# A change to a kernel

A Trainium2 kernel in raw Bass. Each change is traced through the code before it is run; then its result is given, and at the end why.

## The inputs

From the reference program:

~~~python
kernel_name = 'mk_audio_tower_d2_tok_audfeat512_r4_609c74'
~~~

The reference program's inputs, by name, type and shape:

~~~text
x: float32 [8, 64, 750]
L0_tok_W_proj: float32 [128, 64]
L0_tok_b_proj: float32 [128]
L0_tok_W_dw: float32 [128, 3]
L0_tok_b_dw: float32 [128]
L0_tok_W_pw: float32 [128, 128]
L0_tok_b_pw: float32 [128]
L0_tok_gamma: float32 [128]
L0_tok_beta: float32 [128]
L0_attn_fw_W_in: float32 [512, 128]
L0_attn_fw_conv_w: float32 [256, 4]
L0_attn_fw_conv_b: float32 [256]
L0_attn_fw_W_xproj: float32 [64, 256]
L0_attn_fw_W_dt: float32 [256, 32]
L0_attn_fw_b_dt: float32 [256]
L0_attn_fw_A_log: float32 [256, 16]
L0_attn_fw_D_skip: float32 [256]
L0_attn_fw_W_out: float32 [128, 256]
L0_attn_bw_W_in: float32 [512, 128]
L0_attn_bw_conv_w: float32 [256, 4]
L0_attn_bw_conv_b: float32 [256]
L0_attn_bw_W_xproj: float32 [64, 256]
L0_attn_bw_W_dt: float32 [256, 32]
L0_attn_bw_b_dt: float32 [256]
L0_attn_bw_A_log: float32 [256, 16]
L0_attn_bw_D_skip: float32 [256]
L0_attn_bw_W_out: float32 [128, 256]
L0_attn_ln_g: float32 [128]
L0_attn_ln_b: float32 [128]
L0_ffn_Wr: float32 [128, 8]
L0_ffn_br: float32 [8]
L0_ffn_W1: float32 [8, 128, 512]
L0_ffn_b1: float32 [8, 512]
L0_ffn_W2: float32 [8, 512, 128]
L0_ffn_b2: float32 [8, 128]
L1_attn_w_qkv: float32 [128, 1536]
L1_attn_w_gates: float32 [128, 8]
L1_attn_b_gates: float32 [8]
L1_attn_w_out: float32 [512, 128]
L1_attn_b_out: float32 [128]
L1_ffn_ln_g: float32 [128]
L1_ffn_ln_b: float32 [128]
L1_ffn_w_r: float32 [8, 128]
L1_ffn_b_r: float32 [8]
L1_ffn_W1: float32 [8, 128, 512]
L1_ffn_b1: float32 [8, 512]
L1_ffn_W2: float32 [8, 512, 128]
L1_ffn_b2: float32 [8, 128]
~~~

## The kernel

This version passes the check below. Parts that the changes do not touch are left out, as marked.

~~~python
from contextlib import ExitStack
import concourse.bass as bass
from concourse import mybir
ALU = mybir.AluOpType
ACT = mybir.ActivationFunctionType
AX_X = mybir.AxisListType.X
F32 = mybir.dt.float32
F32R = mybir.dt.float32r
U32 = mybir.dt.uint32
B, C_IN, L, D = 8, 64, 750, 128
T, NT = 125, 6
H = L // 2
D_INNER, D_STATE, D_CONV, DT_RANK = 256, 16, 4, 32
E, HID = 8, 512
HEADS, DH = 8, 64
EPS = 1e-5
class Mem:
# ... lines 18 to 20 left out
    def sb(self, name, shape, dt=F32):
        return self.ctx.enter_context(self.nc.sbuf_tensor(f"{self.stage}_{name}", shape, dt))
    def ps(self, name, shape=(128, 2, 512)):
        return self.ctx.enter_context(self.nc.psum_tensor(f"{self.stage}_{name}", list(shape), F32))
    def sem(self, name):
        self.sems.append(self.ctx.enter_context(self.nc.semaphore(f"{self.stage}_{name}")))
        return self.sems[-1]
# ... lines 28 to 33 left out
        self.nc.all_engine_barrier()
def chain(eng, sem, base):
    count = [0]
    def step(ins):
        count[0] += 1
        ins.then_inc(sem, 1)
# ... lines 40 to 48 stand in the diff
def col(ap):
    return ap.rearrange("(p a) -> p a", a=1)
def rows(ap, n):
    return ap.rearrange("(a c) -> a c", a=1).to_broadcast([n, ap.shape[0]])
def backward(ap):
    n = ap.shape[-1]
    return bass.AP(ap.tensor, ap.offset + n - 1, [list(ap.ap[0]), [-1, n]])
def halves(ps):
    return ps[:, :, 0:H]
def split(ap):
    return ap.rearrange("p (a c) -> p a c", a=2)
def tiles3(ps):
    return ps[0:T, :, 0:3 * D]
# ... lines 62 to 67 left out
def ln_stats(nc, x, stats, mv, var_eps, step, spare):
    for k in range(NT):
        ins = nc.vector.bn_stats(stats[:, k], x[:, k])
        if k == NT - 1:
            step(ins)
    nc.vector.memset(spare, 0.0)
    for k in range(NT):
        ins = nc.vector.bn_aggr(mv[:, k], stats[:, k])
        if k == NT - 1:
            step(ins)
    return nc.vector.tensor_scalar(var_eps, mv[:, :, 1], EPS, None, ALU.add)
def ln_apply(nc, out, x, mv, rstd):
    for k in range(NT):
        ins = nc.vector.tensor_scalar(out[:, k], x[:, k], mv[:, k, 0:1], rstd[:, k:k + 1], ALU.subtract, ALU.mult)
    return ins
def stage_tok(nc, a, xln_s, res0_s):
    with ExitStack() as ctx:
# ... lines 85 to 95 left out
        xt = m.sb("xt", [T, 2, NT, D])
        h0 = m.sb("h0", [T, 2, NT, D])
        xn = m.sb("xn", [T, 2, NT, D])
        res = m.sb("res", [T, 2, NT, D])
        fwd, bwd = m.sb("fwd", [D, 2, L]), m.sb("bwd", [D, 2, L])
        stats = m.sb("stats", [T, 2, 2, NT, 6])
        mv = m.sb("mv", [T, 2, 2, NT, 2])
        var_eps, rstd = m.sb("var_eps", [T, 2, 2, NT]), m.sb("rstd", [T, 2, 2, NT])
        pa = [m.ps(f"pa{s}") for s in range(2)]
        pb = [m.ps(f"pb{s}") for s in range(2)]
# ... lines 106 to 108 left out
        pw_done, act_ready, turned, xt_ready = m.sem("pw_done"), m.sem("act_ready"), m.sem("turned"), m.sem("xt_ready")
        var_ready, rstd_ready, xn_ready = m.sem("var_ready"), m.sem("rstd_ready"), m.sem("xn_ready")
        res_ready, turned_back, out_ready = m.sem("res_ready"), m.sem("turned_back"), m.sem("out_ready")
        dve_step, stored = m.sem("dve_step"), m.sem("stored")
# ... lines 113 to 128 left out
        def _(pe):
            pe.wait_ge(w_loaded, 16 * N_W)
            pe.wait_ge(ident_made, 2)
            for i in in_pairs(pe):
                for s in range(2):
                    pe.wait_ge(x_loaded[s], 16 * i + 16)
                    if later(i):
                        pe.wait_ge(xt_ready, 2 * i)
# ... lines 137 to 148 left out
                for s in range(2):
# ... lines 150 to 153 left out
                    last.then_inc(turned, 1)
                for s in range(2):
                    pe.wait_ge(xn_ready, 4 * i + 2 + s + 1)
# ... lines 157 to 159 left out
                    last.then_inc(turned_back, 1)
        @block.scalar
        def _(act_e):
            act_e.wait_ge(w_loaded, 16 * N_W)
            act_e.wait_ge(consts_set, 3)
            for i in in_pairs(act_e):
# ... lines 166 to 171 left out
                for s in range(2):
                    act_e.wait_ge(pw_done, 2 * i + s + 1)
                    if later(i):
                        act_e.wait_ge(turned, 2 * i)
                    nc.scalar.activation(split(act[:, s]), halves(pb[s]), ACT.Silu,
                                         bias=vec[:, 5:6]).then_inc(act_ready, 1)
                for s in range(2):
                    act_e.wait_ge(turned, 2 * i + s + 1)
                    if later(i):
                        act_e.wait_ge(xn_ready, 4 * i)
                    nc.scalar.activation(xt[:, s].rearrange("p (a k) c -> p a (k c)", a=2), tiles3(pa[s]),
                                         ACT.Copy).then_inc(xt_ready, 1)
                for s in range(2):
                    act_e.wait_ge(turned_back, 2 * i + s + 1)
                    if later(i):
                        act_e.wait_ge(stored, 96 * i)
                    nc.scalar.activation(split(fwd[:, s]), halves(pb[s]), ACT.Copy).then_inc(out_ready, 1)
                    act_e.wait_ge(out_ready, 4 * i + 2 * s + 1)
                    nc.scalar.activation(bwd[:, s], backward(fwd[:, s]), ACT.Copy).then_inc(out_ready, 1)
                for s in range(2):
                    act_e.wait_ge(res_ready, 2 * i + s + 1)
                    act_e.dma_start(res0_s[2 * i + s].rearrange("(k p) c -> p k c", p=T), res[:, s]).then_inc(stored, 16)
                    act_e.wait_ge(out_ready, 4 * i + 2 * s + 2)
                    act_e.dma_start(xln_s[4 * i + 2 * s], fwd[:, s]).then_inc(stored, 16)
                    act_e.dma_start(xln_s[4 * i + 2 * s + 1], bwd[:, s]).then_inc(stored, 16)
            act_e.wait_ge(stored, 48 * B)
        @block.vector
        def _(dve):
# ... lines 200 to 204 left out
            for i in in_pairs(dve):
# ... lines 206 to 216 left out
                for s in range(2):
                    dve.wait_ge(xt_ready, 2 * i + s + 1)
                    ln_stats(nc, xt[:, s], stats[:, s, 0], mv[:, s, 0], var_eps[:, s, 0], step, spare[:]).then_inc(var_ready, 1)
                for s in range(2):
                    dve.wait_ge(rstd_ready, 4 * i + s + 1)
                    ln_apply(nc, h0[:, s], xt[:, s], mv[:, s, 0], rstd[:, s, 0]).then_inc(xn_ready, 1)
                    dve.wait_ge(xn_ready, 4 * i + s + 1)
                    step(nc.vector.tensor_tensor(h0[:, s], h0[:, s], gamma[:].unsqueeze(1).to_broadcast([T, NT, D]), ALU.mult))
                    step(nc.vector.tensor_tensor(h0[:, s], h0[:, s], beta[:].unsqueeze(1).to_broadcast([T, NT, D]), ALU.add))
                for s in range(2):
                    ln_stats(nc, h0[:, s], stats[:, s, 1], mv[:, s, 1], var_eps[:, s, 1], step, spare[:]).then_inc(var_ready, 1)
                for s in range(2):
                    dve.wait_ge(rstd_ready, 4 * i + 2 + s + 1)
                    if later(i):
                        dve.wait_ge(turned_back, 2 * i)
                    ln_apply(nc, xn[:, s], h0[:, s], mv[:, s, 1], rstd[:, s, 1]).then_inc(xn_ready, 1)
# ... lines 233 to 246 left out
def stage_mamba(nc, a, xln_s, brow_s, mix_s):
    NG = 2
    UNITS = 2 * D_STATE * NG
# ... lines 250 to 255 left out
    PRO, PER = 14, 16
    with ExitStack() as ctx:
# ... lines 258 to 281 left out
        da, cb, py, pj = m.ps("da"), m.ps("cb"), m.ps("py"), m.ps("pj")
# ... lines 283 to 292 left out
        stored = [m.sem(f"stored{k}") for k in range(2)]
        N_W = 2 * 7
        SOFT = 3 * NG
# ... lines 296 to 355 left out
        def _(pe):
# ... lines 357 to 364 left out
            def proj_in(base, par, e, x):
# ... lines 366 to 370 left out
                if t < NG:
                    ins = nc.tensor.matmul(out, w_tap[:, e, k, t * 128:(t + 1) * 128], xs[:, e, g * H + k:g * H + k + H],
                                           start=(k == 0), stop=(k == D_CONV - 1))
                else:
                    ins = nc.tensor.matmul(out, w_in[:, e, t * 128:(t + 1) * 128],
# ... lines 376 to 449 left out
        def _(act):
# ... lines 451 to 467 left out
            def ev_x(n, par, g):
                act.wait_ge(pj_done, n + 1)
                nc.scalar.activation(xp[:, g * H:(g + 1) * H], pj[0:X_ROWS, par, 0:H], ACT.Copy).then_inc(pj_read, 1)
# ... lines 471 to 474 left out
            def soft(f, c, i, read):
                count = SOFT * f + 3 * c
# ... lines 477 to 479 left out
                elif i == 1:
                    act.wait_ge(soft_step, count + 1)
                    nc.scalar.activation(lt[:, c], lt[:, c], ACT.Exp, scale=-1.0).then_inc(soft_step, 1)
                else:
                    act.wait_ge(soft_step, count + 2)
                    nc.scalar.activation(lt[:, c], lt[:, c], ACT.Ln, bias=1.0).then_inc(soft_step, 1)
            def ev_out(n, par, s, k):
                act.wait_ge(pj_done, n + 1)
                if not (isinstance(s, int) and s == 0):
                    act.wait_ge(stored[k], 16 * s)
                nc.scalar.activation(ost[:, k], bank(par), ACT.Copy).then_inc(pj_read, 1)
                act.wait_ge(pj_read, n + 1)
                act.dma_start(mix_s[s][:, k * H:(k + 1) * H], ost[:, k]).then_inc(stored[k], 16)
# ... lines 493 to 543 left out
            for k in range(2):
                act.wait_ge(stored[k], 16 * SEQS)
# ... lines 546 to 570 left out
        def _(dve):
# ... lines 572 to 607 left out
            def turn(q, d, first, more):
# ... lines 609 to 615 left out
                if more:
                    at(45, lambda: split_bc(f, e, uses(q) + XP[1] + 1))
                    for c, slots in enumerate(((55, 56), (62, 63))):
                        for part, slot in enumerate(slots):
                            at(slot, lambda c=c, part=part: finish_dt(f, e, c, part))
# ... lines 621 to 628 left out
                for j in range(UNITS):
                    k, n, c = unit(j)
                    for step in steps.get(j, []):
# ... lines 632 to 638 left out
                        times_c(j - 1)
                times_c(UNITS - 1)
                if not more:
                    finish_y(q, d, 1)
            run(dve, turn)
# ... lines 644 to 670 stand in the diff
        turned_back, xT_ready, res_ready = m.sem("turned_back"), m.sem("xT_ready"), m.sem("res_ready")
        dve_step, stored = m.sem("dve_step"), m.sem("stored")
        N_W = 2 * (mixed is not None or affine is not None)
        def tiles(ap):
            return ap.rearrange("(k p) c -> p k c", p=T)
        block = m.block()
        @block.sync
        def _(sp):
            if mixed is not None:
                sp.dma_start(gamma[:], rows(a["attn_ln_g"], T)).then_inc(w_loaded, 16)
                sp.dma_start(beta[:], rows(a["attn_ln_b"], T)).then_inc(w_loaded, 16)
# ... lines 682 to 751 stand in the diff
            nc.vector.memset(mhalf[:], -0.5).then_inc(consts_set, 1)
            if N_W:
# ... lines 754 to 807 stand in the diff
    UNITS, LAG = E * J, 3
    W = H + 1
    LO = 32
    p = stage + "_"
    with ExitStack() as ctx:
# ... lines 813 to 821 left out
        xT, xr = m.sb("xT", [D, L]), m.sb("xr", [D, 2, 2, L], F32R)
# ... lines 823 to 842 left out
        wTr_ready, dve_step = m.sem("wTr_ready"), m.sem("dve_step")
        up_done, raw_ready, scaled_ready = m.sem("up_done"), m.sem("raw_ready"), m.sem("scaled_ready")
        hi_ready, lo_ready, down_done = m.sem("hi_ready"), m.sem("lo_ready"), m.sem("down_done")
        y_read, res_done, stored = m.sem("y_read"), m.sem("res_done"), m.sem("stored")
        N_S = 4
        USES = (("b", 1, 1), ("b", 2, 5), ("y", 0, 7), ("b", 3, 9), ("l", 0, 11), ("b", 4, 13), ("b", 5, 17),
                ("t", 0, 19), ("b", 6, 21), ("t", 1, 23), ("b", 7, 25), ("b", 0, 29))
        PRO, PER = 4, len(USES)
# ... lines 851 to 867 left out
        def _(sp):
            def tiles(ap):
                return ap.rearrange("(k p) c -> p k c", p=T)
            def load_x(s):
                sp.dma_start(xT[:], xT_s[s]).then_inc(x_loaded, 16)
            def load_res(s, par):
                sp.dma_start(res[:, par], tiles(res_s[s])).then_inc(res_loaded[par], 16)
            def store(s, par, count):
                sp.wait_ge(res_done, count)
                sp.dma_start(tiles(out[s]), res[:, par]).then_inc(stored, 16)
# ... lines 878 to 884 left out
            def turn(q, par, first, more):
# ... lines 886 to 890 left out
                if more:
                    if not first:
                        sp.wait_ge(stored, 16 * q)
# ... lines 894 to 896 left out
            sp.wait_ge(stored, 16 * B)
        @block.tensor
        def _(pe):
# ... lines 900 to 930 left out
            def turn(q, par, first, more):
# ... lines 932 to 960 left out
                for u in range(UNITS):
# ... lines 962 to 964 left out
                    if u in steps:
                        kind, k, n = steps[u]
# ... lines 967 to 980 left out
        def _(act):
            act.wait_ge(s_loaded, 16 * N_S)
            def split_w(e):
                for src, dst, sem in ((w1, w1r, w1_loaded), (w2, w2r, w2_loaded)):
                    act.wait_ge(sem[e], 16)
                    nc.scalar.activation(dst[:, 0, e], src[:, e], ACT.Copy).then_inc(whi_ready, 1)
# ... lines 987 to 1053 left out
        def _(dve):
# ... lines 1055 to 1067 left out
            def pick_experts(s, n, step):
# ... lines 1069 to 1074 left out
                for k in range(NT):
                    ins = nc.vector.max(best[:, k], lg[:, k])
                step(ins)
                nc.vector.memset(placef[:], 0.0)
                for k in range(NT):
                    ins = nc.vector.max_index(place[:, k], best[:, k], lg[:, k])
# ... lines 1081 to 1111 left out
            def read_y(s):
                dve.wait_ge(down_done, UNITS * (s + 1))
                nc.vector.tensor_copy(split(yT[:]), two(y)).then_inc(y_read, 1)
# ... lines 1115 to 1127 left out
            def turn(q, par, first, more):
# ... lines 1129 to 1151 left out
                for u in range(UNITS):
                    e = u // J
                    if u % J == 0:
                        dve.wait_ge(sm_read, (spread_at[e] if e else (3 if first else PRO - 2 + PER * q)) + 1)
# ... lines 1156 to 1170 left out
def stage_attn(nc, a, xT_s, h_in, h_out):
    UNITS, LAG = HEADS * NT, 3
# ... lines 1173 to 1175 left out
    with ExitStack() as ctx:
# ... lines 1177 to 1183 left out
        xT = m.sb("xT", [D, L])
# ... lines 1185 to 1204 left out
        inverted, scaled, gs_ready, turned = m.sem("inverted"), m.sem("scaled"), m.sem("gs_ready"), m.sem("turned")
# ... lines 1206 to 1210 left out
        res_step, stored = m.sem("res_step"), m.sem("stored")
        N_W = 7
        PRO, PER = 23, 51
        GATES = 46
        def pp_at(q, hd, j, more):
            if not more:
                return PRO + PER * q + 4 * hd + j
            return PRO + PER * q + (7 * hd + j if hd < 7 else 47 + j)
        def act_at(q, hd, j, more):
            if not more:
                return PRO - 1 + (PER - 1) * q + 4 * hd + j
            return PRO - 1 + (PER - 1) * q + (7 * hd + j if hd < 7 else 46 + j)
        PO = 22
        def po_at(q, at):
            return 14 + PO * (q - 1) + at
        def turns(turn):
            def run(eng):
                turn(0, 0, True, True)
                with eng.Fori(0, (B - 2) // 2) as i:
                    turn(2 * i + 1, 1, False, True)
# ... lines 1231 to 1255 stand in the diff
                    project(3 * k + part, 3 * k + part, 0, 0, k, part)
# ... lines 1257 to 1272 stand in the diff
        block = m.block()
        @block.sync
        def _(sp):
            for dst, src in ((w_qkv[:], a["w_qkv"]), (w_g[:], a["w_gates"]), (b_g[:], rows(a["b_gates"], T)),
                             (w_o[:], a["w_out2"]), (b_o[:], rows(a["b_out"], T)),
                             (cos[:], a["rope_cos"]), (sin[:], a["rope_sin"])):
                sp.dma_start(dst, src).then_inc(w_loaded, 16)
            sp.dma_start(xT[:], xT_s[0]).then_inc(x_loaded, 16)
            def rows_of(h, b):
                return h[b].rearrange("(k p) c -> p k c", p=T)
            def next_x(b):
                sp.wait_ge(gt_ready, b)
                sp.dma_start(xT[:], xT_s[b]).then_inc(x_loaded, 16)
            def store(b):
                sp.wait_ge(res_step, 2 * b + 2)
                sp.dma_start(rows_of(h_out, b), res[:]).then_inc(stored, 16)
            sp.dma_start(res[:], rows_of(h_in, 0)).then_inc(res_loaded, 16)
            next_x(1)
            with sp.Fori(0, B - 2) as i:
                next_x(i + 2)
                store(i)
                sp.wait_ge(stored, 16 * i + 16)
                sp.dma_start(res[:], rows_of(h_in, i + 1)).then_inc(res_loaded, 16)
            store(B - 2)
            sp.wait_ge(stored, 16 * (B - 1))
            sp.dma_start(res[:], rows_of(h_in, B - 1)).then_inc(res_loaded, 16)
            store(B - 1)
            sp.wait_ge(stored, 16 * B)
        @block.tensor
        def _(pe):
# ... lines 1303 to 1305 left out
            def turn_head(n, na, q, hd, nh, par, g, qk):
                if g == 0 and qk == 0 and nh == 0:
                    pe.wait_ge(roped_ready, 2 * NT * (q + 2))
                pe.wait_ge(pp_free, n)
                for k in range(3):
                    pair = roped[:, par, 3 * g + k, qk, nh // 2 * 2:nh // 2 * 2 + 2].rearrange("p h c -> p (h c)")
                    last = nc.tensor.transpose(pp[:, k * T:(k + 1) * T], pair, ident[0:T, 0:T])
                last.then_inc(pp_done, 1)
            def project(n, na, b, par, k, part):
                if k == 0 and part == 0:
                    pe.wait_ge(x_loaded, 16 * b + 16)
                pe.wait_ge(pp_free, n)
                nc.tensor.matmul(pp[0:T, :], xT[:, k * T:(k + 1) * T], w_qkv[:, part], start=True,
                                 stop=True).then_inc(pp_done, 1)
            def gates(n, b, par):
                pe.wait_ge(pp_free, n)
                for k in range(NT):
                    last = nc.tensor.matmul(pp[0:T, k * HEADS:(k + 1) * HEADS], xT[:, k * T:(k + 1) * T], w_g[:],
                                            start=True, stop=True)
                last.then_inc(pp_done, 1)
            prologue(turn_head, project, gates)
            def turn(q, par, first, more):
                steps = plan(q, par, more, turn_head, project, gates)
                def scores(u):
                    hd, k = u // NT, u % NT
                    if k == 0:
                        pe.wait_ge(pp_free, (pp_at(q, hd - 1, 3, more) if hd else PRO + PER * q - 1) + 1)
# ... lines 1333 to 1340 left out
                def turn_probs(u):
                    pe.wait_ge(scaled, UNITS * q + u + 1)
                    for g in range(2):
# ... lines 1344 to 1348 left out
                        last.then_inc(turned, 1)
                def times_v(gi, at):
                    hd, vp = gi // 2 % HEADS, par if gi >= 0 else 1 - par
                    pe.wait_ge(lo_ready, 2 * (UNITS * q + 3 * gi + 3))
                    pe.wait_ge(po_free, at)
                    for jk in range(NT):
                        for p, part in enumerate((phi, plo)):
                            last = nc.tensor.matmul(po[:, 0:W], v[:, vp, jk, hd], part[:, gi % 2, jk],
                                                    start=(jk == 0 and p == 0), stop=(jk == NT - 1 and p == 1))
                    last.then_inc(po_done, 1)
                def out_tile(k, at):
                    pe.wait_ge(po_free, at)
                    for hd in range(HEADS):
                        last = nc.tensor.matmul(po[0:T, 0:D], oT[:, hd, k * T:(k + 1) * T], w_o[:, hd],
                                                start=(hd == 0), stop=(hd == HEADS - 1))
                    last.then_inc(po_done, 1)
                pe_slots(q, first, more, scores, turn_probs, times_v, out_tile, steps)
# ... lines 1366 to 1382 stand in the diff
        def _(act):
            act.wait_ge(w_loaded, 16 * N_W)
            act.wait_ge(pads, 2)
            def turn_head(n, na, q, hd, nh, par, g, qk):
                act.wait_ge(pp_done, n + 1)
                if not (isinstance(q, int) and q < 0):
                    act.wait_ge(scored, UNITS * q + NT * hd)
                own, other = rows_of_head(nh)
                at = slice(g * H, (g + 1) * H)
                if qk == 0:
                    nc.scalar.activation(q2[own, nh % 2, at], pp[own, 0:H], ACT.Copy).then_inc(pp_act, 1)
                else:
                    nc.scalar.activation(khh[own, nh % 2, at], pp[own, 0:H], ACT.Copy)
                    nc.scalar.activation(khh[other, nh % 2, at], pp[own, 0:H], ACT.Copy).then_inc(pp_act, 1)
            def project(n, na, b, par, k, part):
                act.wait_ge(pp_done, n + 1)
                if part < 2:
                    if not (isinstance(b, int) and b == 0 and k == 0):
                        act.wait_ge(roped_ready, 2 * (NT * b + k) - 1 + part)
                    nc.scalar.activation(raw[:, part].rearrange("p h c -> p (h c)"), pp[0:T, :], ACT.Copy).then_inc(pp_act, 1)
                    act.wait_ge(pp_act, na + 1)
                    act.sem_inc(pp_free, 1)
                else:
                    if not (isinstance(b, int) and b < 2):
                        act.wait_ge(pv_done, GROUPS * (b - 1))
                    nc.scalar.activation(v[:, par, k, :, 0:DH], pp[0:T, :].rearrange("p (h c) -> p h c", h=HEADS),
                                         ACT.Copy).then_inc(pp_act, 1)
            def gates(n, b, par):
                act.wait_ge(gt_ready, b + 1)
                nc.scalar.activation(ge[:], gt[:], ACT.Exp, scale=-1.0).then_inc(ge_ready, 1)
            prologue(turn_head, project, gates)
            def turn(q, par, first, more):
                steps = plan(q, par, more, turn_head, project, gates)
                def hi(u):
                    U = UNITS * q + u
                    for g in range(2):
                        act.wait_ge(turned, 2 * U + g + 1)
                        if u % 3 == 0 and g == 0 and not (first and u < 6):
                            act.wait_ge(pv_done, GROUPS * q + u // 3 - 1)
                        nc.scalar.activation(phi[:, u // 3 % 2, 3 * g:3 * g + 3, u % 3 * T:(u % 3 + 1) * T],
                                             pt[0:T, g, 0:3 * T].rearrange("p (k t) -> p k t", k=3),
                                             ACT.Copy).then_inc(hi_ready, 1)
                def exp(u):
                    U = UNITS * q + u
                    act.wait_ge(negated, U + 1)
                    if not (first and u < 3):
                        act.wait_ge(turned, 2 * U - 4)
                    src = bass.AP(sc[u % 2], 0, [[1024, T], [513, 2], [1, H]])
                    nc.scalar.activation(split(pr[:, u % 3]), src, ACT.Exp, bias=nm[:, u % 4:u % 4 + 1], scale=SCALE,
                                         accum_out=rs[:, u % 4:u % 4 + 1]).then_inc(exped, 1)
                def evac(kind, x, at):
                    act.wait_ge(po_done, at + 1)
                    if kind == "v":
                        hd, g = x // 2 % HEADS, x % 2
                        nc.scalar.activation(oT[:, hd, g * H:(g + 1) * H], po[:, 0:H], ACT.Copy).then_inc(pv_done, 1)
                        act.wait_ge(pv_done, GROUPS * q + x + 1)
                    else:
                        if x == 0 and not (isinstance(q, int) and q == 1):
                            act.wait_ge(stored, 16 * (q - 1))
                        nc.scalar.activation(ob[:, x], po[0:T, 0:D], ACT.Copy).then_inc(out_evac, 1)
# ... lines 1443 to 1460 stand in the diff
                                if x == 0:
                                    act.wait_ge(stored, 16 * q)
                                act.wait_ge(po_done, at + 1)
                                nc.scalar.activation(ob[:, x], po[0:T, 0:D], ACT.Copy).then_inc(out_evac, 1)
                                act.wait_ge(out_evac, NT * q + x + 1)
# ... lines 1466 to 1468 left out
        def _(dve):
            for part in (phi, plo):
                nc.vector.memset(part[:, :, :, H:W].bitcast(F32), 0.0).then_inc(pads, 1)
            dve.wait_ge(w_loaded, 16 * N_W)
            def turn_head(n, na, q, hd, nh, par, g, qk):
                dve.wait_ge(pp_act, na + 1)
                own, other = rows_of_head(nh)
                at = slice(g * H, (g + 1) * H)
                if qk == 0:
                    nc.vector.tensor_tensor(q2[other, nh % 2, at], pp[own, 0:H], q2[own, nh % 2, at],
                                            ALU.subtract).then_inc(pp_free, 1)
                else:
                    nc.vector.tensor_tensor(kll[other, nh % 2, at], pp[own, 0:H], khh[own, nh % 2, at], ALU.subtract)
                    nc.vector.tensor_tensor(kll[own, nh % 2, at], pp[own, 0:H], khh[own, nh % 2, at],
                                            ALU.subtract).then_inc(pp_free, 1)
            def project(n, na, b, par, k, part):
                if part == 2:
                    dve.wait_ge(pp_act, na + 1)
                    nc.vector.tensor_tensor(v[:, par, k, :, DH:2 * DH], pp[0:T, :].rearrange("p (h c) -> p h c", h=HEADS),
                                            v[:, par, k, :, 0:DH], ALU.subtract).then_inc(pp_free, 1)
            def gates(n, b, par):
                dve.wait_ge(pp_done, n + 1)
                nc.vector.tensor_tensor(gt[:], pp[0:T, 0:NT * HEADS].rearrange("p (k h) -> p k h", k=NT),
                                        b_g[:].unsqueeze(1).to_broadcast([T, NT, HEADS]), ALU.add).then_inc(gt_ready, 1)
                dve.wait_ge(gt_ready, b + 1)
                dve.sem_inc(pp_free, 1)
                dve.wait_ge(ge_ready, b + 1)
                nc.vector.tensor_scalar(ge[:], ge[:], 1.0, None, ALU.add).then_inc(gate_step, 1)
                dve.wait_ge(gate_step, b + 1)
                nc.vector.reciprocal(gate[:, par], ge[:]).then_inc(gate_ready, 1)
            prologue(turn_head, project, gates)
            def turn(q, par, first, more):
                steps = plan(q, par, more, turn_head, project, gates)
# ... lines 1502 to 1515 left out
                for u in range(UNITS):
                    U = UNITS * q + u
                    c = u % 4
                    dve.wait_ge(scored, U + 1)
                    src = bass.AP(sc[u % 2], 0, [[1024, T], [513, 2], [1, H]])
                    nc.vector.tensor_reduce(mx[:, c:c + 1], src, mybir.AxisListType.XY, ALU.max).then_inc(maxed, 1)
                    if not first or u >= 1:
# ... lines 1523 to 1532 stand in the diff
                        lo(u - LAG)
            turns(turn)(dve)
        @block.gpsimd
        def _(pool):
            make_identity(nc, pool, ident, ident_made)
            pool.wait_ge(w_loaded, 16 * N_W)
            OPS = 4
            def rope(b, par, k, part, third):
# ... lines 1541 to 1543 left out
                wide = [T, HEADS, 2, DH // 4]
                c = cos[:, k].unsqueeze(1).unsqueeze(1).to_broadcast(wide)
                s = sin[:, k].unsqueeze(1).unsqueeze(1).to_broadcast(wide)
                x1, x2 = quarters(raw[:, part, :, 0:DH // 2]), quarters(raw[:, part, :, DH // 2:])
                out = roped[:, par, k, part]
                base = 2 * OPS * n + OPS * part + 2 * third
                if third == 0:
                    pool.wait_ge(pp_act, raw_count(b, k, part))
# ... lines 1552 to 1557 left out
                ins = nc.gpsimd.tensor_tensor(dst, dst, tmp[:], op)
                ins.then_inc(rope_step, 1)
# ... lines 1560 to 1562 left out
            def raw_count(b, k, part):
                if isinstance(b, int) and b == 0:
                    return 3 * k + part + 1
                return act_at(b - 1, k, 4 + part, True) + 1
            for k in range(NT):
                for part in range(2):
                    for third in range(2):
                        rope(0, 0, k, part, third)
# ... lines 1571 to 1578 left out
            def turn(q, par, first, more):
                if first:
                    pool.wait_ge(gate_ready, 1)
                def scale(u):
                    U = UNITS * q + u
                    hd, k, c = u // NT % HEADS, u % NT, u % 4
                    pool.wait_ge(inverted, U + 1)
                    gp = par if u >= 0 else 1 - par
                    nc.gpsimd.tensor_tensor(gs[:, c:c + 1], ri[:, c:c + 1], gate[:, gp, k, hd:hd + 1], ALU.mult).then_inc(gs_ready, 1)
                    pool.wait_ge(gs_ready, U + 1)
                    nc.gpsimd.tensor_tensor(pr[:, u % 3], pr[:, u % 3], gs[:, c:c + 1].to_broadcast([T, L]), ALU.mult).then_inc(scaled, 1)
                for u in range(UNITS):
                    if not first or u >= 1:
# ... lines 1592 to 1598 stand in the diff
                        if 0 <= k < NT and off < 4:
                            rope(q + 1, 1 - par, k, off // 2, off % 2)
                if not more:
                    scale(UNITS - 1)
                    finish(q)
            turns(turn)(pool)
FF = ("Wr", "br", "W1", "b1", "W2", "b2")
def layout(inp):
# ... lines 1607 to 1624 left out
    w = inp["L1_attn_w_qkv"].reshape(D, 3, HEADS, DH // 2, 2)
# ... lines 1626 to 1644 left out
def build(nc, a, out):
    def scratch(name, *shape):
        return nc.dram_tensor(name, shape, F32, kind="Internal").ap()
    xln, mix, brow = scratch("xln", 2 * B, D, L), scratch("mix", 2 * B, D, L), scratch("brow", 2, D_STATE, L)
    xT = [scratch(f"xT{i}", B, D, L) for i in range(3)]
# ... lines 1650 to 1671 left out
~~~

## The check

Each version is built for the chip and then run in the instruction-level simulator with its race detector on. The run must end, and the outputs must be finite and agree with the reference within bounds. A version can fail by a data race, a semaphore race, a deadlock, NaN or inf, wrong values, a read of memory that it has not written, or a refusal by the build. The simulator fills memory that was never written with NaN and refuses most reads of bytes that still belong to an earlier tile. The race detector takes semaphore waits and drains, with what follows from them, as order. Queue order serves between TensorE's matmuls and transposes, except in the row-tile case below; on another engine it does not order a compute instruction's write after an earlier compute instruction's read, whatever the distance. It also counts as data races, when nothing orders them, two engines on one PSUM bank and 32-partition quadrant, reads included; two matmuls from different row tiles of one tiling mode into one bank and quadrant; and two Pool instructions in which different Q7 cores both read or both write the same 16 partitions, the cores being counted from each operand's start partition. A wait on an engine's compute instruction covers its earlier compute instructions. Most reads of SBUF or PSUM bytes last written under another tensor's name are refused, padding included.

## Change 1, to the kernel above

~~~diff
--- before.py
+++ after.py
@@ -40,9 +40,9 @@
         eng.wait_ge(sem, base + count[0])
     step.count = count
     return step
-def in_pairs(eng):
+def in_pairs(eng, n=2):
     yield 0
-    with eng.Fori(1, B // 2) as i:
+    with eng.Fori(1, B // n) as i:
         yield i
 def later(i):
     return not isinstance(i, int)
@@ -644,27 +644,28 @@
 def stage_norm(nc, a, stage, h_in, xT_s, res_s, mixed=None, affine=None):
     with ExitStack() as ctx:
         m = Mem(nc, ctx, stage)
+        S = 4
         LN = 1 + (mixed is not None or affine is not None)
         ident = m.sb("ident", [128, 128])
         mhalf = m.sb("mhalf", [T, NT])
         spare = m.sb("spare", [T, 1])
         vec = m.sb("vec", [D, 2])
         gamma, beta = m.sb("gamma", [T, D]), m.sb("beta", [T, D])
-        h = m.sb("h", [T, 2, NT, D])
-        fb = m.sb("fb", [D, 2, 2, L])
-        both = m.sb("both", [D, 2, L])
-        xt = m.sb("xt", [T, 2, NT, D])
-        g = m.sb("g", [T, 2, NT, D])
-        xn = m.sb("xn", [T, 2, NT, D])
-        xT = m.sb("xT", [D, 2, L])
-        stats = m.sb("stats", [T, 2, 2, NT, 6])
-        mv = m.sb("mv", [T, 2, 2, NT, 2])
-        var_eps, rstd = m.sb("var_eps", [T, 2, 2, NT]), m.sb("rstd", [T, 2, 2, NT])
+        h = m.sb("h", [T, S, NT, D])
+        fb = m.sb("fb", [D, S, 2, L])
+        both = m.sb("both", [D, S, L])
+        xt = m.sb("xt", [T, S, NT, D])
+        g = m.sb("g", [T, S, NT, D])
+        xn = m.sb("xn", [T, S, NT, D])
+        xT = m.sb("xT", [D, S, L])
+        stats = m.sb("stats", [T, S, 2, NT, 6])
+        mv = m.sb("mv", [T, S, 2, NT, 2])
+        var_eps, rstd = m.sb("var_eps", [T, S, 2, NT]), m.sb("rstd", [T, S, 2, NT])
         pa = [m.ps(f"pa{s}") for s in range(2)]
         pb = [m.ps(f"pb{s}") for s in range(2)]
         w_loaded, ident_made, consts_set = m.sem("w_loaded"), m.sem("ident_made"), m.sem("consts_set")
-        h_loaded = [m.sem(f"h_loaded{s}") for s in range(2)]
-        fb_loaded = [m.sem(f"fb_loaded{s}") for s in range(2)]
+        h_loaded = [m.sem(f"h_loaded{s}") for s in range(S)]
+        fb_loaded = [m.sem(f"fb_loaded{s}") for s in range(S)]
         both_ready, turned, xt_ready, g_ready = m.sem("both_ready"), m.sem("turned"), m.sem("xt_ready"), m.sem("g_ready")
         silu_ready, h_ready = m.sem("silu_ready"), m.sem("h_ready")
         var_ready, rstd_ready, xn_ready = m.sem("var_ready"), m.sem("rstd_ready"), m.sem("xn_ready")
@@ -682,70 +683,70 @@
             if affine is not None:
                 sp.dma_start(vec[:, 0:1], col(affine[0])).then_inc(w_loaded, 16)
                 sp.dma_start(vec[:, 1:2], col(affine[1])).then_inc(w_loaded, 16)
-            for i in in_pairs(sp):
-                for s in range(2):
+            for i in in_pairs(sp, S):
+                for s in range(S):
                     if mixed is not None:
                         if later(i):
-                            sp.wait_ge(both_ready, 2 * i)
+                            sp.wait_ge(both_ready, S * i)
                         for d in range(2):
-                            sp.dma_start(fb[:, s, d], mixed[4 * i + 2 * s + d]).then_inc(fb_loaded[s], 16)
+                            sp.dma_start(fb[:, s, d], mixed[2 * S * i + 2 * s + d]).then_inc(fb_loaded[s], 16)
                     if later(i):
-                        sp.wait_ge(stored, 64 * i)
-                    sp.dma_start(h[:, s], tiles(h_in[2 * i + s])).then_inc(h_loaded[s], 16)
+                        sp.wait_ge(stored, 32 * S * i)
+                    sp.dma_start(h[:, s], tiles(h_in[S * i + s])).then_inc(h_loaded[s], 16)
         @block.tensor
         def _(pe):
             pe.wait_ge(ident_made, 2)
-            for i in in_pairs(pe):
-                for s in range(2):
+            for i in in_pairs(pe, S):
+                for s in range(S):
                     if mixed is None:
                         break
-                    pe.wait_ge(both_ready, 2 * i + s + 1)
-                    if later(i):
-                        pe.wait_ge(xt_ready, 2 * i)
+                    pe.wait_ge(both_ready, S * i + s + 1)
+                    if later(i) or s >= 2:
+                        pe.wait_ge(xt_ready, S * i + s - 1)
                     for k in range(NT):
-                        last = nc.tensor.transpose(pa[s][0:T, k // 3, (k % 3) * D:(k % 3 + 1) * D],
+                        last = nc.tensor.transpose(pa[s % 2][0:T, k // 3, (k % 3) * D:(k % 3 + 1) * D],
                                                    both[:, s, k * T:(k + 1) * T], ident[:])
                     last.then_inc(turned, 1)
-                for s in range(2):
-                    pe.wait_ge(xn_ready, 2 * LN * i + 2 * (LN - 1) + s + 1)
-                    if later(i):
-                        pe.wait_ge(xT_ready, 2 * i)
+                for s in range(S):
+                    pe.wait_ge(xn_ready, S * LN * i + S * (LN - 1) + s + 1)
+                    if later(i) or s >= 2:
+                        pe.wait_ge(xT_ready, S * i + s - 1)
                     for k in range(NT):
-                        last = nc.tensor.transpose(pb[s][:, k // 3, (k % 3) * T:(k % 3 + 1) * T],
+                        last = nc.tensor.transpose(pb[s % 2][:, k // 3, (k % 3) * T:(k % 3 + 1) * T],
                                                    xn[:, s, k], ident[0:T, 0:T])
                     last.then_inc(turned_back, 1)
         @block.scalar
         def _(act):
             if N_W:
                 act.wait_ge(w_loaded, 16 * N_W)
-            for i in in_pairs(act):
-                for s in range(2):
+            for i in in_pairs(act, S):
+                for s in range(S):
                     if mixed is None:
                         break
-                    act.wait_ge(turned, 2 * i + s + 1)
+                    act.wait_ge(turned, S * i + s + 1)
                     if later(i):
-                        act.wait_ge(g_ready, 2 * i)
-                    nc.scalar.activation(xt[:, s].rearrange("p (a k) c -> p a (k c)", a=2), tiles3(pa[s]),
+                        act.wait_ge(g_ready, S * i)
+                    nc.scalar.activation(xt[:, s].rearrange("p (a k) c -> p a (k c)", a=2), tiles3(pa[s % 2]),
                                          ACT.Copy, scale=0.5).then_inc(xt_ready, 1)
-                for s in range(2):
+                for s in range(S):
                     if mixed is None:
                         break
-                    act.wait_ge(g_ready, 2 * i + s + 1)
+                    act.wait_ge(g_ready, S * i + s + 1)
                     nc.scalar.activation(g[:, s], g[:, s], ACT.Silu).then_inc(silu_ready, 1)
-                for s in range(2):
-                    act.wait_ge(turned_back, 2 * i + s + 1)
+                for s in range(S):
+                    act.wait_ge(turned_back, S * i + s + 1)
                     if later(i):
-                        act.wait_ge(stored, 64 * i)
+                        act.wait_ge(stored, 32 * S * i)
                     if affine is None:
-                        ins = nc.scalar.activation(split(xT[:, s]), halves(pb[s]), ACT.Copy)
+                        ins = nc.scalar.activation(split(xT[:, s]), halves(pb[s % 2]), ACT.Copy)
                     else:
-                        ins = nc.scalar.activation(split(xT[:, s]), halves(pb[s]), ACT.Identity,
+                        ins = nc.scalar.activation(split(xT[:, s]), halves(pb[s % 2]), ACT.Identity,
                                                    scale=vec[:, 0:1], bias=vec[:, 1:2])
                     ins.then_inc(xT_ready, 1)
-                for s in range(2):
-                    act.wait_ge(xT_ready, 2 * i + s + 1)
-                    act.dma_start(tiles(res_s[2 * i + s]), h[:, s]).then_inc(stored, 16)
-                    act.dma_start(xT_s[2 * i + s], xT[:, s]).then_inc(stored, 16)
+                for s in range(S):
+                    act.wait_ge(xT_ready, S * i + s + 1)
+                    act.dma_start(tiles(res_s[S * i + s]), h[:, s]).then_inc(stored, 16)
+                    act.dma_start(xT_s[S * i + s], xT[:, s]).then_inc(stored, 16)
             act.wait_ge(stored, 32 * B)
         @block.vector
         def _(dve):
@@ -754,54 +755,54 @@
                 dve.wait_ge(w_loaded, 16 * N_W)
             per = 2 * LN + 2 * (mixed is not None)
             wide = [T, NT, D]
-            for i in in_pairs(dve):
-                step = chain(dve, dve_step, 2 * per * i)
+            for i in in_pairs(dve, S):
+                step = chain(dve, dve_step, S * per * i)
                 first = 0
                 if mixed is not None:
                     first = 1
-                    for s in range(2):
+                    for s in range(S):
                         dve.wait_ge(fb_loaded[s], 32 * i + 32)
                         if later(i):
-                            dve.wait_ge(turned, 2 * i)
+                            dve.wait_ge(turned, S * i)
                         nc.vector.tensor_tensor(both[:, s], fb[:, s, 0], backward(fb[:, s, 1]), ALU.add).then_inc(both_ready, 1)
-                    for s in range(2):
-                        dve.wait_ge(xt_ready, 2 * i + s + 1)
+                    for s in range(S):
+                        dve.wait_ge(xt_ready, S * i + s + 1)
                         ln_stats(nc, xt[:, s], stats[:, s, 0], mv[:, s, 0], var_eps[:, s, 0], step, spare[:]).then_inc(var_ready, 1)
-                    for s in range(2):
-                        dve.wait_ge(rstd_ready, 2 * LN * i + s + 1)
+                    for s in range(S):
+                        dve.wait_ge(rstd_ready, S * LN * i + s + 1)
                         ln_apply(nc, g[:, s], xt[:, s], mv[:, s, 0], rstd[:, s, 0]).then_inc(xn_ready, 1)
-                        dve.wait_ge(xn_ready, 2 * LN * i + s + 1)
+                        dve.wait_ge(xn_ready, S * LN * i + s + 1)
                         step(nc.vector.tensor_tensor(g[:, s], g[:, s], gamma[:].unsqueeze(1).to_broadcast(wide), ALU.mult))
                         nc.vector.tensor_tensor(g[:, s], g[:, s], beta[:].unsqueeze(1).to_broadcast(wide), ALU.add).then_inc(g_ready, 1)
-                    for s in range(2):
-                        dve.wait_ge(silu_ready, 2 * i + s + 1)
+                    for s in range(S):
+                        dve.wait_ge(silu_ready, S * i + s + 1)
                         dve.wait_ge(h_loaded[s], 16 * i + 16)
                         step(nc.vector.tensor_tensor(h[:, s], h[:, s], g[:, s], ALU.add))
                 for r in range(first, LN):
                     again = r > first
                     x = g if again else h
-                    for s in range(2):
+                    for s in range(S):
                         dve.wait_ge(h_loaded[s], 16 * i + 16)
                         ln_stats(nc, x[:, s], stats[:, s, r], mv[:, s, r], var_eps[:, s, r], step, spare[:]).then_inc(var_ready, 1)
-                    for s in range(2):
-                        dve.wait_ge(rstd_ready, 2 * LN * i + 2 * r + s + 1)
+                    for s in range(S):
+                        dve.wait_ge(rstd_ready, S * LN * i + S * r + s + 1)
                         if later(i):
-                            dve.wait_ge(turned_back, 2 * i)
+                            dve.wait_ge(turned_back, S * i)
                         out = xn if r == LN - 1 else g
                         ln_apply(nc, out[:, s], x[:, s], mv[:, s, r], rstd[:, s, r]).then_inc(xn_ready, 1)
-                        dve.wait_ge(xn_ready, 2 * LN * i + 2 * r + s + 1)
+                        dve.wait_ge(xn_ready, S * LN * i + S * r + s + 1)
                         if r < LN - 1:
                             nc.vector.tensor_tensor(h[:, s], h[:, s], g[:, s], ALU.add).then_inc(res_ready, 1)
-                            dve.wait_ge(res_ready, 2 * i + s + 1)
-                assert step.count[0] == 2 * per
+                            dve.wait_ge(res_ready, S * i + s + 1)
+                assert step.count[0] == S * per
         @block.gpsimd
         def _(pool):
             make_identity(nc, pool, ident, ident_made)
             pool.wait_ge(consts_set, 1)
-            for i in in_pairs(pool):
+            for i in in_pairs(pool, S):
                 for r in range(LN):
-                    for s in range(2):
-                        pool.wait_ge(var_ready, 2 * LN * i + 2 * r + s + 1)
+                    for s in range(S):
+                        pool.wait_ge(var_ready, S * LN * i + S * r + s + 1)
                         nc.gpsimd.tensor_tensor(rstd[:, s, r], var_eps[:, s, r], mhalf[:], ALU.pow).then_inc(rstd_ready, 1)
 def stage_ffn(nc, a, stage, top, xT_s, res_s, out):
     J = HID // 128
@@ -1231,25 +1232,24 @@
                     turn(2 * i + 2, 0, False, True)
                 turn(B - 1, 1, False, False)
             return run
-        def heads(q, par, more):
-            for hd in range(HEADS):
-                if hd == HEADS - 1 and not more:
-                    continue
-                nh, npar = (hd + 1, par) if hd < HEADS - 1 else (0, 1 - par)
-                for j, off in enumerate((0, 0, 1, 2)):
-                    yield 6 * hd + off, hd, nh, npar, j
+        HEAD_AT, PROJECT_AT = (0, 2, 4, 6), (7, 8, 10)
         def plan(q, par, more, turn_head, project, gates):
             steps = {}
-            for slot, hd, nh, npar, j in heads(q, par, more):
-                steps.setdefault(slot, []).append(
-                    lambda hd=hd, nh=nh, npar=npar, j=j: turn_head(pp_at(q, hd, j, more), act_at(q, hd, j, more), q, hd, nh, npar, j // 2, j % 2))
+            for hd in range(HEADS):
+                nh, npar = (hd + 1, par) if hd < HEADS - 1 else (0, 1 - par)
+                if hd < HEADS - 1 or more:
+                    for j, off in enumerate(HEAD_AT):
+                        steps[12 * hd + off] = lambda hd=hd, nh=nh, npar=npar, j=j: turn_head(
+                            pp_at(q, hd, j, more), act_at(q, hd, j, more), q, hd, nh, npar, j // 2, j % 2)
+                if more and hd < NT:
+                    for part, off in enumerate(PROJECT_AT):
+                        steps[12 * hd + off] = lambda k=hd, part=part: project(
+                            pp_at(q, k, 4 + part, more), act_at(q, k, 4 + part, more), q + 1, 1 - par, k, part)
             if more:
-                for k in range(NT):
-                    for part in range(3):
-                        steps.setdefault(6 * k + 3 + part, []).append(
-                            lambda k=k, part=part: project(pp_at(q, k, 4 + part, more), act_at(q, k, 4 + part, more), q + 1, 1 - par, k, part))
-                steps.setdefault(6 * 6 + 3, []).append(lambda: gates(PRO + PER * q + GATES, q + 1, 1 - par))
+                steps[12 * NT + PROJECT_AT[0]] = lambda: gates(PRO + PER * q + GATES, q + 1, 1 - par)
             return steps
+        def nothing():
+            pass
         def prologue(turn_head, project, gates):
             for k in range(NT):
                 for part in range(3):
@@ -1257,16 +1257,14 @@
             gates(18, 0, 0)
             for j in range(4):
                 turn_head(19 + j, 18 + j, -1, HEADS - 1, 0, 0, j // 2, j % 2)
-        def po_uses(q, u, first):
-            if u < 6:
-                if first:
-                    return []
-                return {0: [("v", -2, po_at(q, 0))], 1: [("o", 0, po_at(q, 1))], 2: [("o", 1, po_at(q, 2)), ("o", 2, po_at(q, 3))],
-                        3: [("v", -1, po_at(q, 4))], 4: [("o", 3, po_at(q, 5))], 5: [("o", 4, po_at(q, 6)), ("o", 5, po_at(q, 7))]}[u]
-            if u % 3:
+        def po_uses(q, u, first, after=False):
+            early = {0: ("v", -2), 1: ("o", 0), 2: ("o", 1), 3: ("v", -1), 4: ("o", 2), 5: ("o", 3), 7: ("o", 4), 8: ("o", 5)}
+            if u in early:
+                return [] if first else [(*early[u], po_at(q, list(early).index(u) + (1 if u > 6 and not after else 0)))]
+            if u % 3 or u < 6 or after:
                 return []
             gi = (u - 6) // 3
-            return [("v", gi, gi if first else po_at(q, 8 + gi))]
+            return [("v", gi, gi if first else po_at(q, 8 + gi - (2 if gi == 0 else 0)))]
         def rows_of_head(nh):
             own, other = nh % 2 * DH, (1 - nh % 2) * DH
             return slice(own, own + DH), slice(other, other + DH)
@@ -1366,17 +1364,17 @@
             def pe_slots(q, first, more, scores, turn_probs, times_v, out_tile, steps):
                 for u in range(UNITS):
                     scores(u)
+                    steps.get(2 * u, nothing)()
                     if not first or u >= LAG:
                         turn_probs(u - LAG)
                     for kind, x, at in po_uses(q, u, first):
                         (times_v if kind == "v" else out_tile)(x, at)
-                    for step in steps.get(u, []):
-                        step()
+                    steps.get(2 * u + 1, nothing)()
                 if not more:
-                    for u in range(UNITS, UNITS + 6):
+                    for u in range(UNITS, UNITS + 9):
                         if u < UNITS + LAG:
                             turn_probs(u - LAG)
-                        for kind, x, at in po_uses(q + 1, u - UNITS, False):
+                        for kind, x, at in po_uses(q + 1, u - UNITS, False, True):
                             (times_v if kind == "v" else out_tile)((x + GROUPS) if kind == "v" else x, at)
             turns(turn)(pe)
         @block.scalar
@@ -1443,18 +1441,18 @@
                         act.wait_ge(out_evac, NT * (q - 1) + x + 1)
                     act.sem_inc(po_free, 1)
                 for u in range(UNITS):
+                    steps.get(2 * u, nothing)()
                     if not first or u >= LAG:
                         hi(u - LAG)
                     exp(u)
                     for x in po_uses(q, u, first):
                         evac(*x)
-                    for step in steps.get(u, []):
-                        step()
+                    steps.get(2 * u + 1, nothing)()
                 if not more:
-                    for u in range(UNITS, UNITS + 6):
+                    for u in range(UNITS, UNITS + 9):
                         if u < UNITS + LAG:
                             hi(u - LAG)
-                        for kind, x, at in po_uses(q + 1, u - UNITS, False):
+                        for kind, x, at in po_uses(q + 1, u - UNITS, False, True):
                             if kind == "v":
                                 evac(kind, x + GROUPS, at)
                             else:
@@ -1523,10 +1521,10 @@
                         invert(u - 1)
                     dve.wait_ge(maxed, U + 1)
                     nc.vector.tensor_scalar(nm[:, c:c + 1], mx[:, c:c + 1], -SCALE, None, ALU.mult).then_inc(negated, 1)
+                    steps.get(2 * u, nothing)()
                     if not first or u >= LAG:
                         lo(u - LAG)
-                    for step in steps.get(u, []):
-                        step()
+                    steps.get(2 * u + 1, nothing)()
                 if not more:
                     invert(UNITS - 1)
                     for u in range(UNITS, UNITS + LAG):
@@ -1592,7 +1590,7 @@
                         scale(u - 1)
                     if u == 0 and not first:
                         pool.wait_ge(gate_ready, q + 1)
-                    if u == 7 and not first:
+                    if u == 10 and not first:
                         finish(q - 1)
                     if more:
                         k, off = (u - 5) // 6, (u - 5) % 6
~~~

### Trace

1. Inventory, in diff order.
- `in_pairs` gets `n=2`; `stage_tok` keeps the default.
- `stage_norm`: `S = 4` sample slots in SBUF (`h`, `fb`, `both`, `xt`, `g`, `xn`, `xT`, `stats`, `mv`, `var_eps`, `rstd`). `pa`/`pb` stay two each, indexed `s % 2`. Loops and semaphore counts are rescaled.
- `stage_attn` `plan`: half-slots `HEAD_AT`, `PROJECT_AT` replace `heads`; `nothing` is added.
- `po_uses`: new order of `po` uses.
- PE, ACT and DVE loops: steps at `2*u` and `2*u+1`; on PE and ACT, tail to `UNITS + 9`.
- Pool: `finish(q - 1)` moves from u=7 to u=10.

2. Trips and space. `Fori(1, B // 4)` is `Fori(1, 2)`: i=0 in Python, then i=1, samples 0..7. Four `[T,4,6,128]` tiles take 12288 B each, `fb` 24000, `both` and `xT` 12000 each, the rest under 5 KiB: about 102 KB per partition. That is far below the roughly 208 KiB which the Trainium skill's SBUF page gives. PSUM is unchanged: four two-bank tiles.

3. Does PE overwrite `pa[s % 2]` before ACT has emptied it? The wait is `pe.wait_ge(xt_ready, S * i + s - 1)`.
- i=0: s=2 waits 1 (sample 0 evacuated), s=3 waits 2.
- i=1: s=0 waits 3, the evacuation of s=2 of trip 0 from `pa[0]`; s=1 waits 4; s=3 waits 6.

`pb` with `xT_ready` has the same numbers. ACT evacuates in order s=0..3, needing only `turned` (or `turned_back`), so PE at s=2 is released by ACT's s=0. Closed for race and cycle alike.

4. SBUF reuse at i=1.
- `fb`: `both_ready` ≥ 4, after all four adds.
- `both`: `turned` ≥ 4.
- `xt`: `g_ready` ≥ 4, after the `ln_apply` reads.
- `xn`: `turned_back` ≥ 4.
- `h` and `xT`: `stored` ≥ 128, four samples times two DMAs times 16, all that can have been issued.

`fb_loaded[s]` is per slot; its second pair of DMAs is issued only after the first 32 were consumed. Trip 0's stores do not depend on trip 1, so SP blocking on `stored` is safe.

5. Counts in the norm chain. With `mixed`, LN=2: DVE's `rstd_ready` at i=1, r=1, s=0 is 8+4+1 = 13, and Pool's order r, then s, gives the 13th increment there. PE's `xn_ready` for s=0 at i=0 is 4+1 = 5, the first write of `xn`. With `affine` the same order holds, and `res_ready` is 4i+s+1. Steps per sample: `2*LN` from `ln_stats`, plus two when mixed, so `S * per` agrees with the assertion. `var_eps` is rewritten only after DVE has waited for `rstd_ready`.

6. Attention step order. Keys of head hd are 12hd+0,2,4,6 for `turn_head`, then +7,+8,+10 for `project`; `gates` is 79. They run j=0..3, part 0..2, which is `pp_at` = 7hd+j, 7hd+4+part; head 6 takes 42..45, gates 46, head 7 takes 47..50. No key collides; the largest is 90, u=45. `act_at` skips gates, giving 46 for head 7. Without `more`, 4hd+j for hd<7. All three engines use the same dictionary, so the counts match.

7. Can the earlier placement close a cycle? PE in slot u does `scores(u)`, even step, `turn_probs(u-3)`, `po`, odd step. ACT does even step, `hi(u-3)`, `exp(u)`, evac, odd step. DVE does max/negate(u), even step, `lo(u-3)`, odd step. ACT's even step needs PE's even step, which needs `pp_free` from the previous step. At u=10 that is project part 0 at the odd place of u=9: PE issued its `po` use of u=9 before it, ACT evacuated that, then copied and freed `pp`. DVE's even step needs `pp_act`, which ACT can give without `negated` of slot u. `scores` at 6hd needs `turn_head` j=3, done at 6hd-3. No cycle among printed waits.

8. Is a `turn_head` target still being read? At u=6hd ACT waits `scored` ≥ 48q+6hd before writing buffer `nh % 2`, last read by head hd-1. DVE follows through `pp_act`. For `raw`, project(k=1, part 1) at u=10 waits `roped_ready` for k=0, part 1, which Pool runs at u=7,8. For nh=0, the last rope is at Pool u=38, while PE needs it at u=42. Closed.

9. `po` numbering, steady turn: u0 v-2→0, u1 o0→1, u2 o1→2, u3 v-1→3, u4 o2→4, u5 o3→5, u6 v0→8+0-2=6, u7 o4→6+1=7, u8 o5→8, u9 v1→9. The last, v13 at u=45, is 21; 22 uses equal `PO`. In the tail v0 is absent, `after` gives o4→6, o5→7, and the range to u-UNITS=8 includes both. Dense and ordered.

10. The riskiest overlap: v0 of the new turn comes before o4 and o5 of the old one. ACT writes `oT[:, 0, 0:375]` for g=0; o4 and o5 read columns 500..749. Tiles o0..o2, which read 0..374, precede v0 on PE, and ACT waits `po_done` ≥ at+1, covering them. v1 writes 375..749 only after `po_done` past o5. o3 at u5 follows v-1's evacuation through `po_free`. So the halves never meet.

11. Other users of moved evacuations. `v` part 2, k=0 at u=5 waits `pv_done` ≥ 16q, reached at u=3. `hi(3)` at u=6 needs 16q, also there. The last out tile is evacuated at u=8 and `finish(q-1)` is now at u=10, where off=5 gives no rope. ACT's `ob` reuse waits `stored` ≥ 16(q-1), which needs `finish(q-2)`, one turn earlier. The body of `finish` is left out; its printed place is consistent with these counts.

12. Weighing: no printed line leaves an unordered access, an undercount or a cycle. The riskiest access is the write of `oT` for group 0 before tiles 4 and 5 are read, closed by the disjoint halves and `act.wait_ge(po_done, at + 1)`. What remains is left-out lines and the one-trip loop. Forecast: the version passes.

Verdict before the run: it passes the check (chance of passing: 88 in 100).

### Result

The version failed with a data race.

~~~text
RaceCondition: Single-core race (core 0)
WRITE(n0_fb) without proper synchronization with prior op READ(n0_fb) which is DVE instruction #2656, but this WRITE is only synchronized with DVE instructions through #2654. The current op is SDMA packets on HWDGE queue of SP (qSPDynamicHW) engines 0,1,2,3,4,5,6,7,8,9,10,11,12,13,14,15 (#204 on engine 0).
Prior Instruction I-6862 : DVE TensorTensor wait:S[n0_fb_loaded0]>=32 out=[dt.float32@n0_both_set:[[3000, 128], [1, 750]]] in=[dt.float32@n0_fb_set:[[6000, 128], [1, 750]], dt.float32@n0_fb_set+1499:[[6000, 128], [-1, 750]]] op=AluOpType.add  update:S[n0_both_ready]++1
Current Instruction I-6630 :  SP DMACopy out=[dt.float32@n0_fb_set:[[6000, 128], [1, 750]]] in=[dt.float32@mix_set+768000:[[750, 128], [1, 750]]] queue=qSPDynamicHW mode=Copy oob_is_err=True cce_op=AluOpType.bypass single_packet=False ant_dge_precooked=True  update:S[n0_fb_loaded0]+=16
~~~

## Trying a fix

The write comes from `mix` offset 768000, which is 8 times 96000: i=1, s=0, d=0. The DVE read #2656 is trip 0's add on slot 0, the first to raise `both_ready`. SP is ordered with DVE only through #2654, yet a wait for `both_ready` ≥ 4 would cover all four adds. So that wait was not emitted. It stands under `later(i)`, which is false for every Python int. `Fori(1, B // n)` with n=4 has one trip, and it likely hands over the constant 1 as an int. The calls `in_pairs(..., S)` set this off. All `later(i)` guards of `stage_norm` fall away alike: `turned`, `g_ready`, `turned_back`, `stored`, `xt_ready`, `xT_ready`. A repair must treat every nonzero int as later. Changing `later` restores them all and keeps four slots.

~~~diff
--- before.py
+++ after.py
@@ -46,5 +46,5 @@
         yield i
 def later(i):
-    return not isinstance(i, int)
+    return not isinstance(i, int) or i > 0
 def col(ap):
     return ap.rearrange("(p a) -> p a", a=1)
~~~

With i=1 as an int, SP waits for `both_ready` ≥ 4 and `stored` ≥ 128, and the other engines regain their reuse waits. Trip 0 alone reaches each of those counts, so no cycle appears; i=0 stays excluded, and loop values still give true. The new risk is a left-out caller that passes another int. The attention reordering, not yet reached by the check, may hide a second fault, though its printed counts agree. Passing is likely. Chance of passing: 87 in 100.

The patched version passed the check.

The run confirms that the repaired `later` removes the `fb` race and that the check finds no other fault behind it; it was not run on a chip. It cures the fault, keeps four slots, and gives nothing up. Two corrections. "All `later(i)` guards of `stage_norm` fall away alike" is too wide: `if later(i) or s >= 2:` still emits `xt_ready` and `xT_ready` for s=2 and s=3. "A repair must treat every nonzero int as later" overstates: writing the guards another way would also do.

## Why change 1 failed

The deciding rule comes from the message: a DMA's write into bytes that another engine read earlier must be ordered after that read by waits that are really emitted, directly or through another engine; here it was SP's wait on `both_ready`. A guard that tests the type of the index, not the trip, emits none when the index is a plain integer. The patch differs from the old test only for an integer above 0, and it removed the failure, so the one-trip loop must have yielded 1. In the passing kernel `Fori(1, 4)` has three trips, and the same test emitted the wait. A chip could be harmed too: the Trainium skill's DMA page says DMA engines do not wait on semaphores, only the issuing sequencer does, so the load could overwrite `fb` before DVE read it (not run).

The trace in hindsight. Step 4 went wrong: "`fb`: `both_ready` ≥ 4, after all four adds" takes the wait as emitted at i=1. Step 2 had already found a single trip, i=1, but never asked what type `i` has there, although `later` decides by `isinstance(i, int)`. Setting the one-trip range beside that type test would have raised the question; step 12 named "the one-trip loop" as a remaining doubt and left it untested. Its weighing that no printed line leaves an unordered access is false, for `later` and the loads that it guards are printed.

The other waits of step 4 (`xt`, `both`, `xn`, `h`, `xT`) fall away in the same manner, and so does its remark on SP blocking on `stored`. Its statement that the second pair of `fb` DMAs is issued only after the first 32 were consumed is false too. In step 3 the values 3 and 4 for s=0 and s=1 at i=1 are also not emitted; s=2 and s=3 keep theirs. So its "Closed for race and cycle alike" fails as well in a stage without `mixed`: no printed wait orders PE's write of `pb[0]` at i=1 after ACT's evacuation of s=2 of trip 0.

Some of these missing waits, such as those on `stored` for `h` and `xT`, are likely further races, which no run shows. Others are covered in a stage with `mixed`: DVE waits for all four `xt_ready` counts of the first trip before its adds of the second, which orders the reuse of `both` and `pa`. The patched version emits them all. The attention steps are not contradicted by the result.

To carry over. When a change cuts a loop to one trip, check whether guards on its index, such as `isinstance(i, int)`, still emit their waits: here the one-trip `Fori` gave a plain integer and every wait guarded by `later(i)` alone vanished.
